# A change to a kernel

A Trainium2 kernel in raw Bass. Each change is traced through the code before it is run; then its result is given, and at the end why.

## The inputs

From the reference program:

~~~python
kernel_name = 'mk_xattn_ffn_d1_seqx_r4_ab06d1'
~~~

The reference program's inputs, by name, type and shape:

~~~text
x: float32 [4, 1024, 256]
ctx_1024: float32 [4, 64, 256]
mask_Bx1xSxS2_ik1: int32 [4, 1, 1024, 64]
L0_xattn_Wq: float32 [256, 256]
L0_xattn_bq: float32 [256]
L0_xattn_Wk: float32 [256, 16]
L0_xattn_bk: float32 [16]
L0_xattn_Wv: float32 [256, 16]
L0_xattn_bv: float32 [16]
L0_xattn_Wo: float32 [256, 256]
L0_xattn_bo: float32 [256]
L0_ffn_mix_kernel: float32 [3, 256]
L0_ffn_W1: float32 [9, 256, 64]
L0_ffn_b1: float32 [9, 64]
L0_ffn_W2: float32 [9, 64, 256]
L0_ffn_b2: float32 [9, 256]
L0_ffn_Wo1: float32 [256, 64]
L0_ffn_bo1: float32 [64]
L0_ffn_Wo2: float32 [64, 9]
L0_ffn_bo2: float32 [9]
L0_ffn_gamma: float32 [256]
L0_ffn_beta: float32 [256]
~~~

## The kernel

This version passes the check below. Parts that the changes do not touch are left out, as marked.

~~~python
from contextlib import ExitStack
import numpy as np
import concourse.bass as bass
from concourse import mybir
F32 = mybir.dt.float32
F32R = mybir.dt.float32r
BF16 = mybir.dt.bfloat16
I32 = mybir.dt.int32
ALU = mybir.AluOpType
ACT = mybir.ActivationFunctionType
AX = mybir.AxisListType
P = 128
B, S, D = 4, 1024, 256
SK = 64
H, DK = 16, 16
NPATH, DM = 9, 64
CH = 512
NJ = S // CH
# ... lines 19 to 28 left out
C_MI = C_D2 + 2 * SK
C_SM = C_MI + CH // 2
# ... lines 31 to 62 left out
def layer_program(nc, x, ctx, mask, Wq, bq, Wk, bk, Wv, bv, Wo, bo, mixk, W1, b1, W2, b2,
                  Wo1, bo1, Wo2, bo2, gamma, beta, consts, out):
    with ExitStack() as stack:
# ... lines 66 to 92 left out
        kst, ksth, kstl = sb("kst", [P, 2 * SK]), sb("ksth", [P, 2 * SK], F32R), sb("kstl", [P, 2 * SK], F32R)
# ... lines 94 to 100 left out
        mT = sb("mT", [P, NJ, CH], BF16)
# ... lines 102 to 107 left out
        qr, ql = sb("qr", [P, KD, CH], F32R), sb("ql", [P, KD, CH], F32R)
        mx = sb("mx", [P, NT, H])
        nm = sb("nm", [P, NT, 4, 2 * H], BF16)
        nmT = sb("nmT", [P, CH], BF16)
# ... lines 112 to 138 left out
        y = sb("y", [P, NT, D])
        bc32 = y[:, 0, :].rearrange("p (c n) -> p c n", c=KD)
        ps = stack.enter_context(nc.psum_tensor("ps", [P, 8, CH], F32))
        ident = cst[:, C_ID:C_ID + P]
        ident_b = cst[:, C_IB:C_IB + P // 2].bitcast(BF16)
        mask_ident = cst[:, C_MI:C_MI + CH // 2].bitcast(BF16)
        max_rows = cst[:, C_SM:C_SM + 2 * SK].bitcast(BF16)
        def bf16_bank(bank):
            return ps[:, bank, 0:CH // 2].bitcast(BF16)
        s_ident, s_rows, s_cst = sem("identity_loaded"), sem("score_constants_loaded"), sem("other_constants_loaded")
        s_ctx, s_wk, s_wq = sem("context_loaded"), sem("key_value_weights_loaded"), sem("wq_loaded")
        s_bq = sem("bq_loaded")
        s_wo_in, s_wf = sem("wo_loaded"), sem("ffn_weights_loaded")
        s_x = [sem(f"x_loaded{j}") for j in range(NJ)]
        s_m = [sem(f"mask_loaded{j}") for j in range(NJ)]
        s_bc32, s_bcr = sem("spread_constants_loaded"), sem("spread_constants_rounded")
        s_init = sem("memsets_done")
        s_wqh, s_wql, s_w1h, s_w1l = sem("wq_hi"), sem("wq_lo"), sem("w1_hi"), sem("w1_lo")
        s_w2h, s_w2l, s_ones = sem("w2_hi"), sem("w2_lo"), sem("b2_selector_ones")
        s_setup_pe, s_setup_v = sem("setup_products"), sem("setup_copies")
        s_km = sem("score_operands_built")
        s_ln1s, s_ln1p = sem("ln1_stats"), sem("ln1_mean_and_var")
        s_ln1v, s_ln1r, s_ln1b, s_ln1 = sem("ln1_var"), sem("ln1_rstd"), sem("ln1_bias"), sem("ln1_done")
        s_ln2s, s_ln2p = sem("ln2_stats"), sem("ln2_mean_and_var")
        s_ln2v, s_ln2r, s_ln2b, s_ln2 = sem("ln2_var"), sem("ln2_rstd"), sem("ln2_bias"), sem("ln2_done")
        s_ln3s, s_ln3p = sem("ln3_stats"), sem("ln3_mean_and_var")
        s_ln3v, s_ln3r, s_ln3 = sem("ln3_var"), sem("ln3_rstd"), sem("ln3_done")
        s_ln1d = sem("first_ln1_upper_tiles")
        s_mb, s_xb = sem("mask_bias"), sem("x_plus_bo")
        s_mTp, s_mT = sem("maskT_in_psum"), sem("maskT_copied")
        s_xTp, s_xTh, s_xTl = sem("xT_in_psum"), sem("xT_hi"), sem("xT_lo")
        s_qp, s_q, s_qr, s_ql = sem("q_in_psum"), sem("q_copied"), sem("q_rounded"), sem("q_remainder")
        s_kr = sem("keys_rounded_and_whole")
        s_sn, s_mx = sem("scores_for_max"), sem("max_taken")
        s_nmh, s_nm = sem("negmax_hi"), sem("negmax_split")
        s_nTp, s_nT = sem("negmaxT_in_psum"), sem("negmaxT_copied")
        s_st, s_e = sem("scoresT_in_psum"), sem("exp_done")
        s_o, s_dn, s_osb = sem("pv_in_psum"), sem("denominators_in_psum"), sem("pv_copied")
        s_inv, s_invh = sem("denominators_inverted"), sem("inverse_rounded")
        s_rd, s_bc, s_oT = sem("inverse_split"), sem("inverse_spread"), sem("attn_normalised")
        s_wo, s_x1 = sem("wo_in_psum"), sem("x1_done")
        s_x2p, s_x2T = sem("x2T_in_psum"), sem("x2T_copied")
        s_early1, s_early2, s_early, s_earlyh = sem("early_one_term"), sem("early_two_terms"), sem("early_mixed"), sem("early_hi")
        s_earlyl, s_edge = sem("early_lo"), sem("last_column_products")
        s_mix1, s_mix2, s_xm = sem("mix_one_term"), sem("mix_two_terms"), sem("mixed")
        s_xmh, s_xml = sem("mixed_hi"), sem("mixed_lo")
        s_f, s_fa, s_fv = sem("ffn_slot_filled"), sem("ffn_slot_read_by_act"), sem("ffn_slot_read_by_dve")
        s_th = sem("tanh_taken")
        s_gsum, s_gmax, s_gcand, s_oh = sem("gate_sum"), sem("gate_max"), sem("gate_cand"), sem("onehot")
        s_x1b, s_yg, s_yo = sem("x1_plus_beta"), sem("times_gamma"), sem("out_ready")
        s_lf, s_lfa, s_lfv = sem("last_ffn_filled"), sem("last_ffn_read_by_act"), sem("last_ffn_read_by_dve")
        s_lhh, s_lhl, s_lones = sem("last_selected_hi"), sem("last_selected_lo"), sem("last_b2_selector_ones")
        s_lyg, s_lx1b, s_lyo = sem("last_times_gamma"), sem("last_x1_plus_beta"), sem("last_out_ready")
        s_tb, s_tn, s_tg, s_ty = sem("tail_bias"), sem("tail_normalised"), sem("tail_times_gamma"), sem("tail_out_ready")
        s_xh2f, s_hh, s_hl = sem("xh2_kept"), sem("selected_hi"), sem("selected_lo")
        s_out = [sem(f"out_stored{j}") for j in range(NJ)]
        def at(b, per_row, n):
            return b * per_row + n
        xr = x.rearrange("b (j k p) d -> p b j k d", p=P, k=NT)
# ... lines 198 to 203 stand in the diff
            return slice(64 * a, 64 * a + 64)
        def banks_for_max(n, f):
            return (6, 2) if n and not f else (2, 4)
        def row_broadcast(vec, n, parts=P):
            return vec.rearrange("(o n) -> o n", o=1).broadcast_to([parts, n])
        HALVES = ((0, 1), (2, 3))
        LAST_GROUPS = ((0, 1), (2,), (3,))
        BEFORE_TAIL = NJ * (B - 1)
        TAIL_LN = (ln3, ln2)
        NFA, NFV, NU = NM, NM + 3, 2 * NM + 3
        class Path:
            def __init__(self, filled, read_by_act, read_by_dve, hi_done, lo_done):
                self.s_f, self.s_fa, self.s_fv, self.s_hh, self.s_hl = filled, read_by_act, read_by_dve, hi_done, lo_done
            def filled(self, b, j, use):
                return self.count(b, j, NU, self.uses.index(use) + 1)
            def read_by_act(self, b, j, n):
                return self.count(b, j, NFA, n)
            def read_by_dve(self, b, j, n):
                return self.first + self.count(b, j, NFV, n)
        class Usual(Path):
            uses = ["h0", "h4", "h1", "gate", "rep0", "h2", "h3", "rep1", "rep2", "rep3", "rep4", "w2a", "w2b"]
            by_act = [u in ("h4", "h0", "h1", "h2", "h3") for u in uses]
            w2 = HALVES
            first = 1
            def count(self, b, j, per, n):
                return at(b, NJ * per, j * per + n)
            def bank(self, j, use):
                return 6 + (j * NU + self.uses.index(use)) % 2
            def h(self, m, rows=slice(0, P)):
                return hs[rows, m, :]
            def selected(self, m, r):
                return hs[0:r, m, :] if m < 4 else h4s[0:r, :]
            def hi(self, m, r):
                return hmh[0:r, m, :]
            def lo(self, m, r):
                return hml[0:r, m, :]
            def x(self, k):
                return xh2f[:, k, :]
        class BehindSteps(Usual):
            uses = ["h0", "h4", "h1", "gate", "h2", "h3", "rep0", "rep1", "rep2", "rep3", "rep4", "w2a", "w2b"]
            by_act = [u in ("h4", "h0", "h1", "h2", "h3") for u in uses]
        class Last(Path):
            uses = ["h4", "h0", "h1", "gate", "h2", "h3", "rep0", "rep1", "rep2", "rep3", "rep4", "w2a", "w2b", "w2c"]
            banks = {"h4": 4, "h0": 0, "h1": 1, "h2": 2, "h3": 3, "gate": 5, "rep0": 0, "rep1": 1, "rep2": 2, "rep3": 3,
                     "rep4": 4, "w2a": 5, "w2b": 0, "w2c": 1}
            w2 = LAST_GROUPS
            first = 0
            def count(self, b, j, per, n):
                return n
            def bank(self, j, use):
                return self.banks[use]
            def h(self, m, rows=slice(0, P)):
                return e[rows, m, :]
            def selected(self, m, r):
                return e[0:r, m, :] if m < 4 else e[0:r, 5, :]
            def hi(self, m, r):
                return lhh[0:r, m, :] if m < 4 else xTh[0:r, 0, :]
            def lo(self, m, r):
                return qr[0:r, m, :] if m < KD else lhl[0:r, m - KD, :] if m < 4 else xTl[0:r, 0, :]
            def x(self, k):
                group = [k in tiles for tiles in self.w2].index(True)
                i = self.w2[group].index(k)
                return ps[:, self.banks[("w2a", "w2b", "w2c")[group]], i * D:(i + 1) * D]
# ... lines 267 to 273 left out
        def _(sp):
# ... lines 275 to 323 left out
            for half in range(2):
                h = slice(2 * half, 2 * half + 2)
                sp.wait_ge(s_ty, half + 1)
                sp.dma_start(outr[:, B - 1, 0, h], y[:, h, :]).then_inc(s_out[0], 16)
                sp.wait_ge(s_lyo, half + 1)
# ... lines 329 to 332 left out
        def _(pe):
# ... lines 334 to 371 left out
            def t1(b, j, bank, mask_bank=2):
                first = (b, j) == (0, 0)
                if first:
                    pe.wait_ge(s_ln1d, 1)
                else:
                    mask_transposed(b, j, mask_bank)
                pe.wait_ge(s_ln1, at(b, NJ, j + 1))
                if mask_bank == 2:
                    pe.wait_ge(s_nT, at(b, NJ, j))
                pe.wait_ge(s_q, at(b, NJ * KD, j * KD))
                pe.wait_ge(s_qr, at(b, NJ, j))
                for c in range(KD):
                    if bank == 0:
                        pe.wait_ge(s_x2T, at(b, NJ * KD, (j - 2) * KD + c + 1))
                    for k in range(NT):
                        mm = nc.tensor.transpose(ps[:, bank + c, k * P:(k + 1) * P], xh1[:, k, c * P:(c + 1) * P], ident)
                    mm.then_inc(s_xTp, 1)
                if first:
                    mask_transposed(b, j, mask_bank)
            def wq(b, j, bank, first_f=False):
                pe.wait_ge(s_xTl, at(b, NJ, j + 1))
                if first_f:
                    pe.wait_ge(s_x1, at(b, 2 * NJ, 2 * j - 2))
                elif bank == 0:
                    pe.wait_ge(s_x2T, at(b, NJ * KD, (j - 1) * KD))
                for m in range(KD):
                    ms = slice(m * P, (m + 1) * P)
                    two_pass(ps[:, bank + m, :], (lambda k: wqh[:, k, ms], lambda k: wql[:, k, ms]), lambda k: xTh[:, k, :])
                    third_pass(ps[:, bank + m, :], lambda k: wqh[:, k, ms], lambda k: xTl[:, k, :]).then_inc(s_qp, 1)
            def scores_for_max(b, j, k, banks):
                if k == 0:
                    pe.wait_ge(s_qr, at(b, NJ, j + 1))
                    pe.wait_ge(s_km, at(b, 3, 1))
                    pe.wait_ge(s_mT, at(b, NJ, j + 1))
                if banks[k % 2] == 2 and k < 2:
                    pe.wait_ge(s_rd, at(b, NJ, j))
                if banks[k % 2] == 4 and k < 2:
                    pe.wait_ge(s_oT, at(b, 2 * NJ, 2 * j))
                if banks[k % 2] == 6 and k < 2:
                    pe.wait_ge(s_q, at(b, NJ * KD, (j + 1) * KD))
                if k >= 2:
                    pe.wait_ge(s_mx, at(b, NJ * NT, j * NT + k - 1))
                ks = slice(k * P, (k + 1) * P)
                bank = banks[k % 2]
                for a in range(2):
                    r = half_rows(a)
                    nc.tensor.matmul(ps[:, bank + a, :], mT[r, j, ks], mask_ident[r, :], start=True, stop=False)
                for m in range(KD):
                    for a in range(2):
                        r = half_rows(a)
                        mm = nc.tensor.matmul(ps[:, bank + a, m * 256:(m + 1) * 256], qr[r, m, ks], kmx[r, :],
                                              start=False, stop=(m == KD - 1))
                mm.then_inc(s_sn, 1)
            def negmax_transposed(b, j, bank, n):
                pe.wait_ge(s_nm, at(b, NJ, j + 1))
                if n:
                    pe.wait_ge(s_q, at(b, NJ * KD, (j + 1) * KD))
                for k in range(NT):
                    mm = nc.tensor.transpose(bf16_bank(bank)[:, k * P:(k + 1) * P], nm[:, k, :, :], ident_b)
                mm.then_inc(s_nTp, 1)
            def scores_transposed(b, j, t, front):
# ... lines 433 to 459 stand in the diff
                if front and f:
                    pe.wait_ge(s_q, at(b, NJ * KD, (j + 2) * KD))
                else:
                    pe.wait_ge(s_x2T, at(b, NJ * KD, j * KD))
                for half in range(2):
                    pe.wait_ge(s_e, at(b, NJ * 4, j * 4 + 2 * half + 2))
                    for p in range(4):
                        mm = nc.tensor.matmul(ps[32 * p:32 * p + 32, half, :], vd[:, :], e[:, 4 * half + p, :],
                                              start=True, stop=True)
                mm.then_inc(s_o, 1)
                for p in range(NPAIR):
                    for k in range(NT):
                        mm = nc.tensor.matmul(ps[32 * k:32 * k + 32, 2, 0:P], cst[:, C_E + 32 * p:C_E + 32 * p + 32],
                                              e[:, p, k * P:(k + 1) * P], start=(p == 0), stop=(p == NPAIR - 1))
                mm.then_inc(s_dn, 1)
            def spread(b, j):
                pe.wait_ge(s_rd, at(b, NJ, j + 1))
                pe.wait_ge(s_osb, at(b, NJ, j + 1))
                for c in range(KD):
                    for k in range(NT):
                        mm = nc.tensor.matmul(ps[:, SPREAD_BANKS[k], c * P:(c + 1) * P], bc[quarter(k), c, :],
                                              rDs[quarter(k), :], start=True, stop=True)
                mm.then_inc(s_bc, 1)
            def project_out(b, j, tiles):
                pe.wait_ge(s_oT, at(b, 2 * NJ, 2 * j + tiles[0] // 2 + 1))
                for k in tiles:
                    for c in range(KD):
                        mm = nc.tensor.matmul(ps[:, k // 2, (k % 2) * D:(k % 2 + 1) * D], osb[:, c, k * P:(k + 1) * P],
                                              wo[:, c, :], start=(c == 0), stop=(c == KD - 1))
                mm.then_inc(s_wo, 1)
            def t2(b, j, bank=0):
                pe.wait_ge(s_x1, at(b, 2 * NJ, 2 * (j + 1)))
                pe.wait_ge(s_ln2, at(b, NJ, j + 1))
                for c in range(KD):
                    for k in range(NT):
                        mm = nc.tensor.transpose(ps[:, bank + c, k * P:(k + 1) * P], xh2[:, j, k, c * P:(c + 1) * P], ident)
                    mm.then_inc(s_x2p, 1)
            def take_slot(b, j, use, L):
                if L is last:
                    if use == "h4":
                        pe.wait_ge(s_x2T, at(b, NJ * KD, NJ * KD))
                        pe.wait_ge(s_oT, at(b, 2 * NJ, 2 * NJ))
                    elif use[:3] == "rep":
                        pe.wait_ge(L.s_fa, min(int(use[3]) + 2, NFA))
                    elif use == "w2a":
                        pe.wait_ge(L.s_fv, 1)
                    elif use == "w2b":
                        pe.wait_ge(L.s_fv, 2)
                    elif use == "w2c":
                        pe.wait_ge(L.s_fv, 3)
                else:
                    before = j * NU + L.uses.index(use) - 2
                    if before < 0:
                        pe.wait_ge(L.s_fv, L.read_by_dve(b, 0, before + 1))
                    else:
                        act = L.by_act[before % NU]
                        reads = sum(L.by_act[i % NU] == act for i in range(before + 1))
                        if act:
                            pe.wait_ge(L.s_fa, at(b, NJ * NFA, reads))
# ... lines 519 to 535 left out
            def rep(b, j, m, L=usual):
                o = take_slot(b, j, f"rep{m}", L)
                if m == 0:
                    pe.wait_ge(s_oh, at(b, NJ, j + 1))
                for k in range(NT):
                    ks = slice(k * P, (k + 1) * P)
                    for a in range(2):
                        p = 2 * m + a
                        if p < NPATH:
                            sel = oh[:, k, p:p + 1].broadcast_to([P, DM])
                            mm = nc.tensor.matmul(o[a * DM:(a + 1) * DM, ks], sel, ident_b, start=True, stop=True)
                        else:
                            mm = nc.tensor.matmul(o[DM:, ks], oh[:, k, :], ident_b,
                                                  start=True, stop=True)
                mm.then_inc(L.s_f, 1)
            def w2_product(b, j, k, terms, L=usual):
                group = [k in tiles for tiles in L.w2].index(True)
                use, i = ("w2a", "w2b", "w2c")[group], L.w2[group].index(k)
                if i == 0 and terms == "hi":
                    take_slot(b, j, use, L)
                o = ps[:, L.bank(j, use), i * D:(i + 1) * D]
                ks = slice(k * P, (k + 1) * P)
                for m in range(NM):
                    r = rows_of(m)
                    if terms == "hi":
                        if k == 0:
                            pe.wait_ge(L.s_hh, L.count(b, j, NM, m + 1))
                        nc.tensor.matmul(o, L.hi(m, r)[:, ks], w2h[0:r, m, :], start=(m == 0), stop=False)
                        nc.tensor.matmul(o, L.hi(m, r)[:, ks], w2l[0:r, m, :], start=False, stop=False)
                    else:
                        if k == 0:
                            pe.wait_ge(L.s_hl, L.first + L.count(b, j, NM, m + 1))
                        mm = nc.tensor.matmul(o, L.lo(m, r)[:, ks], w2h[0:r, m, :], start=False, stop=(m == NM - 1))
                if k == L.w2[group][-1] and terms == "lo":
                    mm.then_inc(L.s_f, 1)
            def w2_tiles(b, j, tiles, L=usual):
                for k in tiles:
                    w2_product(b, j, k, "hi", L)
                    w2_product(b, j, k, "lo", L)
            def step(n, front, f, after, late=None):
                banks = banks_for_max(n, f)
                fb = 0 if f else 6
                if n:
                    scores_transposed(*n, 0, front)
                if late:
                    wq(*front, fb, f)
                    t2(*late, 6 if f else 0)
                    scores_transposed(*n, 1, front)
                if f:
                    w1(*f, 0)
                    w1(*f, 4)
                if n and not late:
                    scores_transposed(*n, 1, front)
                if front and not late and n != (0, 0):
                    wq(*front, fb)
                if not n:
                    values()
                if f:
                    w1(*f, 1)
                    gate(*f)
                if n:
                    pv(*n, front, f)
                if f:
                    rep(*f, 0)
                    w1(*f, 2)
                    w1(*f, 3)
                elif front:
                    scores_for_max(*front, 0, banks)
                    scores_for_max(*front, 1, banks)
                if not n:
                    t1(*after, 6, 1)
                if n:
# ... lines 608 to 617 stand in the diff
                    scores_for_max(*front, 3, banks)
                if not n:
                    wq(*after, fb)
                if n:
# ... lines 622 to 633 stand in the diff
                    w2_product(*f, 2, "hi")
                    w2_product(*f, 0, "lo")
                    w2_tiles(*f, (1,))
                    w2_product(*f, 2, "lo")
                if f and front:
                    w2_tiles(*f, (3,))
                if front:
                    negmax_transposed(*front, 3 if f else 6 if n else 0, n)
                if after and n and not f:
                    t1(*after, 6)
                if f:
                    t2(*n)
                if f and not front:
                    w2_tiles(*f, (3,))
                if after and f:
                    t1(*after, 0)
            context_transposed()
            t1(0, 0, 6)
            keys()
            pe.wait_ge(s_wqh, 1)
            pe.wait_ge(s_wql, 1)
            pe.wait_ge(s_rows, 16)
            step(None, (0, 0), None, (0, 1))
            pe.wait_ge(s_cst, 16)
            pe.wait_ge(s_bcr, 1)
            pe.wait_ge(s_wo_in, 32)
            step((0, 0), (0, 1), None, (1, 0))
            step((0, 1), (1, 0), None, (1, 1), (0, 0))
            for done in (s_w1h, s_w1l, s_w2h, s_w2l):
                pe.wait_ge(done, 1)
            for r in range(1, B - 1):
                step((r, 0), (r, 1), (r - 1, 0), (r + 1, 0), (0, 1) if r == 1 else None)
                step((r, 1), (r + 1, 0), (r - 1, 1), (r + 1, 1))
            step((B - 1, 0), (B - 1, 1), (B - 2, 0), None)
            step((B - 1, 1), None, (B - 2, 1), None)
            f0, f1 = (B - 1, 0), (B - 1, 1)
            w1(*f0, 0, behind)
            w1(*f0, 4, behind)
            w1(*f0, 1, behind)
            gate(*f0, behind)
            w1(*f0, 2, behind)
            w1(*f0, 3, behind)
            rep(*f0, 0, behind)
            rep(*f0, 1, behind)
            w1(*f1, 4, last)
            rep(*f0, 2, behind)
            w1(*f1, 0, last)
            rep(*f0, 3, behind)
            w1(*f1, 1, last)
            rep(*f0, 4, behind)
            gate(*f1, last)
            w1(*f1, 2, last)
            w1(*f1, 3, last)
            for m in range(NM):
                rep(*f1, m, last)
            w2_tiles(*f0, range(NT), behind)
            w2_tiles(*f1, range(NT), last)
        @block.scalar
        def _(act):
            def load(dst, src, s):
                act.dma_start(dst, src).then_inc(s, 16)
            load(ctx_in, ctx.rearrange("b s d -> s b d"), s_ctx)
            load(wq32, Wq.rearrange("(c p) n -> p c n", p=P), s_wq)
            load(wk[:, :, :], Wk.rearrange("(c p) n -> p c n", p=P), s_wk)
            load(wv[:, :, :], Wv.rearrange("(c p) n -> p c n", p=P), s_wk)
            load(bks[:, :], bk.rearrange("(h p o) -> h p o", h=1, o=1).broadcast_to([P // DK, DK, 1]), s_wk)
            load(bvs[:, :], row_broadcast(bv, DK), s_wk)
            load(bqs[:, :], bq.rearrange("(c p) -> p c", p=P), s_bq)
            def wq_high():
                act.wait_ge(s_wq, 16)
                nc.scalar.activation(wqh[:, :, :], wq32, ACT.Copy).then_inc(s_wqh, 1)
            def split_ffn_weights():
                act.wait_ge(s_wf, 16 * WF_LOADS)
                nc.scalar.activation(w1h[:, :, :], w1_32, ACT.Copy).then_inc(s_w1h, 1)
                nc.scalar.activation(w2h[:, 0:4, :], w2_32[:, 0:4, :], ACT.Copy)
                r = DM + NPATH
                nc.scalar.activation(w2h[0:r, 4, :], w2_32[0:r, 4, :], ACT.Copy).then_inc(s_w2h, 1)
            def mask_copy(b, j, mask_bank):
                act.wait_ge(s_mTp, at(b, NJ, j + 1))
                nc.scalar.activation(mT[:, j, :], bf16_bank(mask_bank), ACT.Copy).then_inc(s_mT, 1)
            def copies_t1(b, j, bank, first=False, mask_bank=2):
                if not first:
                    act.wait_ge(s_st, at(b, NJ * NPAIR, (j - 1) * NPAIR))
                    mask_copy(b, j, mask_bank)
                act.wait_ge(s_qp, at(b, NJ * KD, j * KD))
                for c in range(KD):
                    act.wait_ge(s_xTp, at(b, NJ * KD, j * KD + c + 1))
                    nc.scalar.activation(xTh[:, c, :], ps[:, bank + c, :], ACT.Copy).then_inc(s_xTh, 1)
                if first:
                    mask_copy(b, j, mask_bank)
            def q_copy(b, j, bank):
                if (b, j) == (0, 0):
                    act.wait_ge(s_bq, 16)
                act.wait_ge(s_st, at(b, NJ * NPAIR, j * NPAIR))
                for m in range(KD):
                    act.wait_ge(s_qp, at(b, NJ * KD, j * KD + m + 1))
                    nc.scalar.activation(q[:, m, :], ps[:, bank + m, :], ACT.Identity, bias=bqs[:, m:m + 1]).then_inc(s_q, 1)
            def q_round(b, j):
                act.wait_ge(s_q, at(b, NJ * KD, (j + 1) * KD))
                nc.scalar.activation(qr[:, :, :], q[:, :, :], ACT.Copy).then_inc(s_qr, 1)
            def maxima(b, j, bank):
                act.wait_ge(s_nTp, at(b, NJ, j + 1))
                act.wait_ge(s_st, at(b, NJ * NPAIR, j * NPAIR))
                nc.scalar.activation(nmT[:, :], bf16_bank(bank), ACT.Copy).then_inc(s_nT, 1)
            def softmax_exp(b, j, half):
# ... lines 739 to 746 stand in the diff
                nc.scalar.activation(osb[:, :, :], ps[:, 0:2, :], ACT.Copy).then_inc(s_osb, 1)
            def copy_t2(b, j, bank=0):
                act.wait_ge(s_xm, at(b, NJ * KD, 0))
                for c in range(KD):
                    act.wait_ge(s_x2p, at(b, NJ * KD, j * KD + c + 1))
                    nc.scalar.activation(x2T[:, c, 1 + j * CH:1 + (j + 1) * CH], ps[:, bank + c, :], ACT.Copy).then_inc(s_x2T, 1)
            def layernorm1_apply(b, j):
                act.wait_ge(s_xTp, at(b, NJ * KD, j * KD))
                act.wait_ge(s_ln1b, at(b, NJ, j + 1))
                for k in range(NT // 2 if (b, j) == (0, 0) else NT):
                    a = nc.scalar.activation(xh1[:, k, :], xin[:, j, k, :], ACT.Identity,
                                             bias=ln1[5][:, k:k + 1], scale=ln1[7][:, k:k + 1])
                a.then_inc(s_ln1, 1)
            def layernorm2_apply(b, j):
                act.wait_ge(s_ln2b, at(b, NJ, j + 1))
                for k in range(NT):
                    a = nc.scalar.activation(xh2[:, j, k, :], x1[:, j, k, :], ACT.Identity,
                                             bias=ln2[5][:, k:k + 1], scale=ln2[7][:, k:k + 1])
                a.then_inc(s_ln2, 1)
            def mixed_hi(b, j):
                for c in range(KD):
                    act.wait_ge(s_xm, at(b, NJ * KD, j * KD + c + 1))
                    nc.scalar.activation(xmh[:, c, j * CH:(j + 1) * CH], xm[:, c, :], ACT.Copy).then_inc(s_xmh, 1)
            def early_mixed_hi(b):
                for c in range(KD):
                    act.wait_ge(s_early, at(b, KD, c + 1))
                    nc.scalar.activation(xmh[:, c, 0:CH - 1], xm[:, c, 0:CH - 1], ACT.Copy).then_inc(s_earlyh, 1)
            def hidden(b, j, m, L=usual):
                act.wait_ge(L.s_f, L.filled(b, j, f"h{m}"))
                bank = L.bank(j, f"h{m}")
                if L is not last and m == 0:
                    act.wait_ge(s_hl, 1 + at(b, NJ * NM, j * NM))
                if m == 4:
                    if L is last:
                        act.wait_ge(s_dn, at(b, NJ, NJ))
                        act.wait_ge(s_f, usual.filled(b, 0, "gate"))
                    nc.scalar.activation(thT[DM:, :], ps[DM:, bank, :], ACT.Tanh, bias=b1s[DM:, 4:5]).then_inc(s_th, 1)
                    nc.scalar.activation(L.h(4, slice(0, DM)), ps[0:DM, bank, :], ACT.Identity,
                                         bias=b1s[0:DM, 4:5]).then_inc(L.s_fa, 1)
                else:
                    nc.scalar.activation(L.h(m), ps[:, bank, :], ACT.Identity, bias=b1s[:, m:m + 1]).then_inc(L.s_fa, 1)
            def keep_xh2(b, j):
                act.wait_ge(s_yg, 1 + at(b, NJ, j))
                nc.scalar.activation(xh2f[:, :, :], xh2[:, j], ACT.Copy).then_inc(s_xh2f, 1)
            def selected_hi(b, j, m, L=usual):
                act.wait_ge(L.s_fv, L.read_by_dve(b, j, m + 2))
                r = rows_of(m)
                nc.scalar.activation(L.hi(m, r), L.selected(m, r), ACT.Copy).then_inc(L.s_hh, 1)
            def step(n, front, f, after, late=None):
                if n:
                    softmax_exp(*n, 0)
                if late and f:
                    copy_t2(*late, 6)
                    softmax_exp(*n, 1)
                    q_copy(*front, 0)
                elif late:
                    copy_t2(*late)
                    softmax_exp(*n, 1)
                    q_copy(*front, 6)
# ... lines 806 to 850 left out
            nc.scalar.activation(tables[:, :], halfneg[:, :], ACT.Exp)
# ... lines 852 to 885 left out
            for i, half in enumerate(HALVES):
                act.wait_ge(s_tb, i + 1)
                for k in half:
# ... lines 889 to 892 left out
        def _(dve):
# ... lines 894 to 989 left out
            def q_round(b, j):
                for m in range(KD):
                    dve.wait_ge(s_q, at(b, NJ * KD, j * KD + m + 1))
                    a = v.tensor_copy(qr[:, m, :], q[:, m, :])
                a.then_inc(s_qr, 1)
            def take_max(b, j, k, banks):
                dve.wait_ge(s_sn, at(b, NJ * NT, j * NT + k + 1))
                bank = banks[k % 2]
                v.tensor_reduce(mx[:, k, :].rearrange("p (a h) -> p a h", a=2),
                                ps[:, bank:bank + 2, :].rearrange("p a (h s) -> p a h s", s=SK),
                                AX.X, ALU.max).then_inc(s_mx, 1)
# ... lines 1001 to 1015 left out
            def attn_normalise(b, j):
                dve.wait_ge(s_bc, at(b, NJ, j + 1))
                dve.wait_ge(s_osb, at(b, NJ, j + 1))
                for half in range(2):
                    h, banks = slice(2 * half * P, 2 * (half + 1) * P), slice(SPREAD_BANKS[2 * half], SPREAD_BANKS[2 * half] + 2)
                    o = osb[:, :, h].rearrange("p c (k t) -> p k c t", k=2)
                    v.tensor_tensor(o, o, ps[:, banks, 0:KD * P].rearrange("p k (c t) -> p k c t", c=KD),
                                    ALU.mult).then_inc(s_oT, 1)
            def x1_stats(b, j, half):
                c = at(b, NJ, j + 1)
                h = slice(2 * half, 2 * half + 2)
                dve.wait_ge(s_xb, c)
                dve.wait_ge(s_wo, at(b, 2 * NJ, 2 * j + half + 1))
                v.tensor_tensor(x1[:, j, h, :], ps[:, half, :].rearrange("p (k d) -> p k d", d=D), x1[:, j, h, :],
                                ALU.add).then_inc(s_x1, 1)
                dve.wait_ge(s_x1, at(b, 2 * NJ, 2 * j + half + 1))
                row_stats(lambda k: x1[:, j, k, :], ln2, (2 * half, 2 * half + 1)).then_inc(s_ln2s, 1)
                if half:
# ... lines 1034 to 1093 left out
            def select(b, j, m, L=usual):
                dve.wait_ge(L.s_fa, L.read_by_act(b, j, min(m + 2, NFA)))
                dve.wait_ge(L.s_f, L.filled(b, j, f"rep{m}"))
                r = rows_of(m)
                v.tensor_tensor(L.selected(m, r), L.h(m, slice(0, r)), ps[0:r, L.bank(j, f"rep{m}"), :],
# ... lines 1099 to 1111 left out
                x = xh2f[:, k:k + n, :] if L is not last else xh2[:, 1, k:k + n, :]
                v.tensor_tensor(x if L is not last else product, x, product, ALU.add).then_inc(L.s_fv, 1)
            def residual_row_stats(b, j, group, L=usual):
                dve.wait_ge(L.s_fv, L.read_by_dve(b, j, NFV - 1 + group))
                row_stats(L.x, TAIL_LN[L is last], L.w2[group]).then_inc(s_ln3s, 1)
            def residual_stats(b, j, half):
                c = at(b, NJ, j + 1)
                residual_row_stats(b, j, half)
                if half:
                    variance(ln3, (s_ln3s, s_ln3p, s_ln3v), c, 2 * c)
            def tail_variance(i, stats, sign=1.0):
                ln, tiles = TAIL_LN[i // 2], HALVES[i % 2]
                t = slice(tiles[0], tiles[-1] + 1)
                dve.wait_ge(s_ln3s, 2 * BEFORE_TAIL + stats)
                for k in tiles:
                    a = v.bn_aggr(ln[1][:, k, 0:2], ln[0][:, k].rearrange("p a c -> p (a c)"))
                a.then_inc(s_ln3p, 1)
                dve.wait_ge(s_ln3p, BEFORE_TAIL + i + 1)
                v.tensor_scalar(ln[3][:, t], ln[1][:, t, 0], sign, None, ALU.mult)
                v.tensor_scalar(ln[6][:, t], ln[1][:, t, 1], EPS, None, ALU.add).then_inc(s_ln3v, 1)
            def layernorm3_apply(b, j):
                c = at(b, NJ, j + 1)
                normalise(lambda k: xh2f[:, k, :], lambda k: xh2f[:, k, :], ln3, s_ln3r, s_ln3, c)
            def step(n, front, f, after, late=None):
                banks = banks_for_max(n, f)
                if after:
                    layernorm1_stats(*after)
                if n and n == (0, 0):
                    ffn_weights_lo()
                if late and f:
                    last_column(late[0])
                elif late:
                    dve.wait_ge(s_wf, 16 * WF_LOADS)
                    early_mix(late[0])
                if f and f[1] == 0:
                    second_mix(f[0])
                if f and n[1] == NJ - 1:
                    early_mix(n[0])
                if front and not f:
                    q_round(*front)
                if not n:
                    values()
                if f:
                    argmax(*f)
                    select(*f, 0)
                if n:
                    invert(*n)
                if front and not f:
                    take_max(*front, 0, banks)
                    take_max(*front, 1, banks)
                if not n:
                    x_lo(*after, 6)
                if n:
                    attn_normalise(*n)
                if f:
                    select(*f, 1)
                    select(*f, 2)
                    if front:
                        take_max(*front, 0, banks)
# ... lines 1171 to 1182 stand in the diff
                    if front:
                        take_max(*front, 2, banks)
                        take_max(*front, 3, banks)
                        split_max(*front)
                    if n:
                        x1_stats(*n, 0)
                        x1_stats(*n, 1)
                if f:
                    residual(*f, 0)
                    residual_stats(*f, 0)
                if f and not front:
                    last_column(n[0])
                if f:
                    residual(*f, 1)
                    residual_stats(*f, 1)
                if f and front and n[1] == NJ - 1:
                    last_column(n[0])
                if n and not front:
                    second_mix(n[0])
                if after and n:
                    x_lo(*after, 0 if f else 6)
                if f and front:
                    layernorm3_apply(*f)
                elif n and front:
                    layernorm2_apply(*n)
            layernorm1_stats(0, 0)
            transposed_context_copied()
            first_layernorm1_upper()
            memsets()
            key_weights_repeated()
            wq_lo()
            x_lo(0, 0, 6)
            keys()
            step(None, (0, 0), None, (0, 1))
            step((0, 0), (0, 1), None, (1, 0))
            step((0, 1), (1, 0), None, (1, 1), (0, 0))
            for r in range(1, B - 1):
                step((r, 0), (r, 1), (r - 1, 0), (r + 1, 0), (0, 1) if r == 1 else None)
                step((r, 1), (r + 1, 0), (r - 1, 1), (r + 1, 1))
            step((B - 1, 0), (B - 1, 1), (B - 2, 0), None)
            step((B - 1, 1), None, (B - 2, 1), None)
            f0, f1 = (B - 1, 0), (B - 1, 1)
            argmax(*f0, behind)
            layernorm3_apply(B - 2, 1)
            mixed_lo(*f1)
            for m in range(NM):
                select(*f0, m, behind)
            v.memset(e[DM:, 4, :], 1.0).then_inc(s_lones, 1)
            argmax(*f1, last)
            dve.wait_ge(s_lones, 1)
            for m in range(NM):
                select(*f1, m, last)
            for m in range(NM):
                last_selected_lo(*f1, m)
            for half in range(2):
                residual(*f0, half, behind)
                residual_row_stats(*f0, half, behind)
                tail_variance(half, half + 1, -1.0)
            residual(*f1, 0, last)
# ... lines 1242 to 1253 left out
        def _(pool):
# ... lines 1255 to 1260 left out
            def operands(b):
# ... lines 1262 to 1264 left out
                for keys in (kst, ksth):
# ... lines 1266 to 1268 left out
                g.tensor_tensor(kstl[:, :], kst[:, :], ksth[:, :].bitcast(F32), ALU.subtract).then_inc(s_km, 1)
# ... lines 1270 to 1288 left out
            def q_lo(b, j):
                pool.wait_ge(s_qr, at(b, NJ, j + 1))
                for c in range(KD):
                    g.tensor_tensor(ql[:, c, :], q[:, c, :], qr[:, c, :].bitcast(F32), ALU.subtract).then_inc(s_ql, 1)
# ... lines 1293 to 1438 left out
~~~

## The check

Each version is built for the chip and then run in the instruction-level simulator with its race detector on. The run must end, and the outputs must be finite and agree with the reference within bounds. A version can fail by a data race, a semaphore race, a deadlock, NaN or inf, wrong values, a read of memory that it has not written, or a refusal by the build. The simulator fills memory that was never written with NaN and refuses most reads of bytes that still belong to an earlier tile.

## Change 1, to the kernel above

~~~diff
--- before.py
+++ after.py
@@ -198,6 +198,7 @@
         outr = out.rearrange("b (j k p) d -> p b j k d", p=P, k=NT)
         mr = mask.rearrange("b o (j k p) s -> p (b o) j k s", p=P, k=NT)
         SPREAD_BANKS = (0, 1, 4, 5)
+        PAIR_ORDER = (0, 2, 1, 3)
         def quarter(g):
             return slice(32 * g, 32 * g + 32)
         def half_rows(a):
@@ -433,27 +434,26 @@
                 if t == 0:
                     if front:
                         pe.wait_ge(s_mT, at(b, NJ, j + 2))
-                    else:
-                        pe.wait_ge(s_nT, at(b, NJ, j + 1))
                     pe.wait_ge(s_q, at(b, NJ * KD, (j + 1) * KD))
                     pe.wait_ge(s_km, at(b, 3, 2))
                     pe.wait_ge(s_mx, at(b, NJ * NT, (j + 1) * NT))
+                for g in PAIR_ORDER:
+                    if t and g < 2:
+                        pe.wait_ge(s_e, at(b, NJ * 4, j * 4 + g + 1))
+                    nc.tensor.matmul(ps[:, 2 + PAIR_ORDER.index(g), :], ksth[quarter(g), :], qr[quarter(g), t, :], start=True, stop=False)
                 for g in range(4):
-                    if t and g % 2 == 0:
-                        pe.wait_ge(s_e, at(b, NJ * 4, j * 4 + g // 2 + 1))
-                    nc.tensor.matmul(ps[:, 2 + g, :], ksth[quarter(g), :], qr[quarter(g), t, :], start=True, stop=False)
-                for g in range(4):
-                    nc.tensor.matmul(ps[:, 2 + g, :], kstl[quarter(g), :], qr[quarter(g), t, :], start=False, stop=False)
+                    nc.tensor.matmul(ps[:, 2 + PAIR_ORDER.index(g), :], kstl[quarter(g), :], qr[quarter(g), t, :], start=False, stop=False)
                 pe.wait_ge(s_ql, at(b, NJ * KD, j * KD + t + 1))
                 for g in range(4):
-                    nc.tensor.matmul(ps[:, 2 + g, :], ksth[quarter(g), :], ql[quarter(g), t, :], start=False, stop=False)
-                for g in (0, 2, 1, 3):
-                    r = half_rows(g // 2)
-                    nc.tensor.matmul(ps[:, 2 + g, :], mask_ident[r, 0:P], mT[r, j, :], start=False, stop=False)
+                    nc.tensor.matmul(ps[:, 2 + PAIR_ORDER.index(g), :], ksth[quarter(g), :], ql[quarter(g), t, :], start=False, stop=False)
                 if t == 0:
                     pe.wait_ge(s_nT, at(b, NJ, j + 1))
                 for g in range(4):
-                    nc.tensor.matmul(ps[:, 2 + g, :], max_rows[quarter(g), t * P:(t + 1) * P], nmT[quarter(g), :],
+                    nc.tensor.matmul(ps[:, 2 + PAIR_ORDER.index(g), :], max_rows[quarter(g), t * P:(t + 1) * P], nmT[quarter(g), :],
+                                     start=False, stop=False)
+                for g in PAIR_ORDER:
+                    r = half_rows(g // 2)
+                    nc.tensor.matmul(ps[:, 2 + PAIR_ORDER.index(g), :], mask_ident[r, 0:P], mT[r, j, :],
                                      start=False, stop=True).then_inc(s_st, 1)
             def pv(b, j, front, f):
                 pe.wait_ge(s_km, at(b, 3, 3))
@@ -608,10 +608,9 @@
                     spread(*n)
                 if f:
                     rep(*f, 1)
+                    rep(*f, 2)
                     if front:
                         scores_for_max(*front, 0, banks)
-                    rep(*f, 2)
-                    if front:
                         scores_for_max(*front, 1, banks)
                 elif front:
                     scores_for_max(*front, 2, banks)
@@ -622,12 +621,11 @@
                     project_out(*n, (0, 1))
                 if f:
                     rep(*f, 3)
-                    if front:
-                        scores_for_max(*front, 2, banks)
                     rep(*f, 4)
                 if n:
                     project_out(*n, (2, 3))
                 if f and front:
+                    scores_for_max(*front, 2, banks)
                     scores_for_max(*front, 3, banks)
                 if f:
                     w2_product(*f, 0, "hi")
@@ -739,8 +737,9 @@
                 act.wait_ge(s_dn, at(b, NJ, j))
                 for i in (2 * half, 2 * half + 1):
                     act.wait_ge(s_st, at(b, NJ * NPAIR, j * NPAIR + 2 * i + 2))
-                    bank = 2 + 2 * (i % 2)
-                    nc.scalar.activation(e[:, 2 * i:2 * i + 2, :], ps[:, bank:bank + 2, :], ACT.Exp).then_inc(s_e, 1)
+                    g = i % 2
+                    nc.scalar.activation(e[:, 4 * half + g:4 * half + g + 3:2, :], ps[:, 2 + 2 * g:4 + 2 * g, :],
+                                         ACT.Exp).then_inc(s_e, 1)
             def pv_copy(b, j):
                 act.wait_ge(s_o, at(b, NJ, j + 1))
                 act.wait_ge(s_wo, at(b, 2 * NJ, 2 * j))
@@ -1171,12 +1170,11 @@
                         take_max(*front, 1, banks)
                     select(*f, 3)
                     select(*f, 4)
-                    if front:
-                        take_max(*front, 2, banks)
                     if n:
                         x1_stats(*n, 0)
                         x1_stats(*n, 1)
                     if front:
+                        take_max(*front, 2, banks)
                         take_max(*front, 3, banks)
                         split_max(*front)
                 else:
~~~

### Trace

1. The hunks in order.
 - New constant `PAIR_ORDER = (0, 2, 1, 3)`.
 - `scores_transposed`: the `else: pe.wait_ge(s_nT, at(b, NJ, j + 1))` arm goes. Group g moves from bank 2+g to bank 2+index. The mask matmuls move after the max matmuls and now carry `stop=True` and the `s_st` increments.
 - PE `step`: `rep(*f, 2)` moves ahead of `scores_for_max` 0.
 - PE `step`: `scores_for_max` 2 moves behind `rep` 4 and `project_out(*n, (2, 3))`.
 - `softmax_exp`: one ACTIVATE now writes planes of `e` two apart, from banks 2+2g and 3+2g.
 - DVE `step`: `take_max` 2 moves behind both `x1_stats`.

2. Bank map. The index of g in (0,2,1,3) gives g=0 bank 2, g=2 bank 3, g=1 bank 4, g=3 bank 5. All five matmul families use the same expression, so each bank holds one group: `ksth` opens it with start, then `kstl`, `ql`, max rows, and mask as the stop. Each output is a whole 512-column bank, so one start's zero region touches no other group. The sums have the same terms as before. Consistent.

3. Does the exponential put each group in its old plane? For half 0, i=0: g=0, `e[:, 0:3:2, :]` is planes 0 and 2, from banks 2 and 3, which hold groups 0 and 2. For i=1: planes 1 and 3 from banks 4 and 5, groups 1 and 3. For half 1: `4:7:2` is planes 4, 6 and `5:8:2` is 5, 7. `pv` reads `e[:, 4 * half + p, :]`, at most plane 7, so the extent is unchanged. Dim 0 remains the partitions and the step of 2 planes is a free-dimension step. The values land correctly.

4. Counts of `s_st` and `s_e`. The last loop runs `for g in PAIR_ORDER`, so increments land for banks 2, 3, 4, 5. ACT waits 2i+2: for i=0 the value 2 means banks 2, 3; for i=1 the value 4 means banks 4, 5; for i=3 the value 8, with `NPAIR` 8 per j. For t=1 the start loop waits `s_e` j*4+1 at g=0, before banks 2 and 3, and j*4+2 at g=1, before banks 4 and 5. Those are exactly the reads of i=0 and i=1. Closed by the `if t and g < 2` line.

5. Can moving the mask matmuls release `nmT` or `mT` too early? `maxima` rewrites `nmT` after `s_st` reaches j*NPAIR. The increments now sit on matmuls issued after all the max matmuls of that t, and the Trainium skill's page on TensorE states that MATMULs start and complete in program order. `mask_copy` in `copies_t1` waits on `s_st`, which now stands on the very reader of `mT`. Closed.

6. Row tiles. The last max matmul is g=3 on rows 96-127 into bank 5; the first mask matmul is rows 0-63 into bank 2, the next rows 64-127 into bank 3. Neighbours on disjoint row groups have different banks. In one bank the rows of max g lie inside the mask half g//2, so those two overlap in row group. No two concurrent row tiles share a bank.

7. PE and DVE order in a step with f and front. PE: rep1, rep2, max-scores 0 and 1, project (0,1), rep3, rep4, project (2,3), max-scores 2 and 3. DVE: select 1, select 2, take_max 0 and 1, select 3, select 4, x1_stats 0 and 1, take_max 2 and 3, split_max. Could they wait in a ring? In `Usual.uses`, rep2's slot follows h3 (an ACT read), rep3's follows rep1 (select 1), rep4's follows rep2 (select 2); both selects are earlier on DVE. Max-scores 2 waits `s_mx` for k=0, also earlier. `x1_stats` needs `s_wo`, which PE now issues before max-scores 2. Each wait points backwards, so no ring is seen on these two engines.

8. The removed wait. What did `s_nT` protect at t=0 beyond `nmT`? `negmax_transposed(*front, 3 if f else 6 if n else 0, n)` writes bank 3 when f is present. ACT's `maxima` reads that bank: `nc.scalar.activation(nmT[:, :], bf16_bank(bank), ACT.Copy).then_inc(s_nT, 1)`. The next `scores_transposed` writes bank 3, now as its second matmul (g=2), ahead of the remaining `s_nT` wait.

9. Middle trip, n=(1,1) with front (2,0). In the preceding step `after` was (2,0), and `t1(*after, 0)` has mask_bank 2, so `pe.wait_ge(s_nT, at(b, NJ, j))` is `s_nT` ≥ 4, covering (1,1). The front arm's `s_mT` wait covers bank 2. For n=(3,0) the preceding step had after=(3,1), and `t1` waited 7, covering (3,0). These trips hold without the removed arm.

10. Last trip, n=(3,1), front None. The preceding step is `step((B - 1, 0), (B - 1, 1), (B - 2, 0), None)`: f is present, so the negated maxima of (3,1) go to bank 3. `after` is None, so no `t1` and no `s_nT` wait of 8 follows. After `negmax_transposed` PE issues only `t2(3,0)`, then `scores_transposed(3,1)` at t=0. Its waits there: `s_q` ≥ 16, needed already before the transposes; `s_km`, from the pool; `s_mx` ≥ 32, reached before `split_max`, hence before `s_nm` and the transposes. None is raised by `maxima`.

11. Could `t2` order it indirectly? It waits `s_x1` 16 (DVE, from `x1_stats`, which now precedes `split_max`) and `s_ln2` for (3,0). If ACT runs `layernorm2_apply` after `maxima`, ACT's strict FIFO would make `s_ln2` imply the read. ACT's order there lies in left-out lines 806 to 850. The printed order points the other way: `x1_stats` for (3,0) finishes on DVE before take_max 2 and 3 and `split_max`, so layernorm 2 is ready well before the transposes exist. No printed line orders the read.

12. Consequence at bank 3: the start matmul of g=2 needs only `qr` and `ksth`, long ready, so it can follow the transposes closely while ACT must still wait for `s_nTp` and read 512 columns. That is a PE write against an ACT read of one bank in all quadrants. The Trainium skill's page on PSUM says such a pair is not arbitrated and raises a collision. The surviving `s_nT` wait comes only after the `ksth`, `kstl` and `ql` matmuls have overwritten bank 3.

13. Weighing. The bank permutation, the `e` planes, counts and reordered steps close. The one open place is bank 3 in the last step, where the removed arm was the only printed ordering between ACT's `maxima` read and PE's overwrite. It would be met first as an unordered access pair; wrong maxima would be secondary. The doubt is the unseen ACT order of `maxima` and layernorm 2. The forecast is a data race on bank 3 of PSUM.

Verdict before the run: it fails with a data race (chance of passing: 24 in 100).

### Result

The version failed with a data race.

~~~text
PsumBankConflict: PSUM bank conflict (core 0): Activation READ(ps) and the earlier PE WRITE(ps) both use PSUM bank 3, partitions 0-31, and nothing orders them: the earlier instruction is PE instruction #1843 and engine Activation is only synchronized with PE instructions through #1824.
Prior Instruction I-2439 :  PE Matmult out=[dt.float32@ps_set+1536:[[4096, 128], [1, 512]]] in=[dt.float32r@ql_set+65536:[[1024, 32], [1, 512]], dt.float32r@ksth_set+8192:[[128, 32], [1, 128]]] start_tensor_calc=False stop_tensor_calc=False tile_size=(32, 128) tile_position=(64, 0) 
Current Instruction I-3544 : ACT Activation wait:S[scoresT_in_psum]>=56 out=[dt.bfloat16@nmT_set:[[512, 128], [1, 512]]] in=[dt.bfloat16@ps_set+3072:[[8192, 128], [1, 512]], 0, 1, 0] func=ActivationFunctionType.Copy  update:S[negmaxT_copied]++1
~~~

## Trying a fix

Steps 8, 10 and 12 found it. The wait for 56 on `scoresT_in_psum` is 48 + 8, `maxima` of (3,1). `ps_set+1536`, tile row 64 and `ql_set+65536` are bank 3, g=2, t=0. The repair must order that read before the start matmul.

~~~diff
--- before.py
+++ after.py
@@ -435,4 +435,6 @@
                     if front:
                         pe.wait_ge(s_mT, at(b, NJ, j + 2))
+                    else:
+                        pe.wait_ge(s_nT, at(b, NJ, j + 1))
                     pe.wait_ge(s_q, at(b, NJ * KD, (j + 1) * KD))
                     pe.wait_ge(s_km, at(b, 3, 2))
~~~

With `front` None the wait asks for 8, which the `maxima` read of (3,1) raises, so every write of bank 3 follows that read. The read needs only the issued transposes and `s_st` 56 from (3,0), so no ring arises. Steps with a front take the same path as in the failing version, and `t1` orders them. The bank permutation and the moved maxima stay. A fault in the last step or the tail could still be hidden, but none is seen. Chance of passing: 93 in 100.

The patched version passed the check.

The patched version passed, so with this wait the check finds no conflict on bank 3; it was not run on a chip. The claim that no ring arises also rested on what ACT executes before `maxima`, which stands in left-out lines 806 to 850; the run, which ended, bears it out. The patch cures the fault. In the last step it gives up the overlap of the `ksth`, `kstl` and `ql` matmuls with `maxima`. Banks 2, 4 and 5 wait too. The forecast's "`t1` orders them" is false for n=(0,0): its maxima lie in bank 0, which `scores_transposed` does not write.

## Why change 1 failed

The Trainium skill's page on PSUM gives the rule: two engines must not access one bank × quadrant at the same time, and software has to order them. Before the change the `else` arm held every score matmul of a trip without `front` behind ACT's read of the maxima. The later `s_nT` wait protects only the use of `nmT`, since it stands after three families of matmuls that already write the bank.

A chip would be harmed: it does not arbitrate, and either a collision or overwritten maxima can follow (not run).

The trace in hindsight. Steps 8, 10 and 12 decided it. Step 11 is false in "It waits `s_x1` 16": `at(b, 2 * NJ, 2 * (j + 1))` for (3,0) is 3·4+2 = 14. It also left ACT's order open on left-out lines. The first result settles that: PE had passed `t2` and written bank 3 before `maxima` ran, so `s_ln2` gave no ordering behind `maxima`. Step 12 stressed the g=2 start matmul; the message names the later g=2 `ql` matmul on the same bank, which step 12 also listed as preceding the surviving wait.

To carry over. When a semaphore wait that looks like a duplicate of a later one is removed, check which PSUM bank the matmuls between the two places write and whether the semaphore's producer still reads it, above all in the last trip, where a neighbouring step's waits no longer run.
